# A change to a kernel

A Trainium2 kernel in raw Bass. Each change is traced through the code before it is run; then its result is given, and at the end why.

## The inputs

From the reference program:

~~~python
kernel_name = 'mk_seq_postln_d2_jaxref_r8_59ee39'
~~~

The reference program's inputs, by name, type and shape:

~~~text
L0_attn_x: float32 [16, 256, 256]
L0_attn_W_in: float32 [256, 1312]
L0_attn_A_log: float32 [64]
L0_attn_dt_bias: float32 [64]
L0_attn_B_norm_bias: float32 [1, 64]
L0_attn_C_norm_bias: float32 [1, 64]
L0_attn_W_out: float32 [512, 256]
L0_ffn_wq_gate: int32 [704, 256]
L0_ffn_s_gate: float32 [704]
L0_ffn_wq_up: int32 [704, 256]
L0_ffn_s_up: float32 [704]
L0_ffn_wq_down: int32 [256, 704]
L0_ffn_s_down: float32 [256]
L1_attn_w_qkv: float32 [768, 256]
L1_attn_w_swiglu: float32 [2048, 256]
L1_attn_w_out: float32 [256, 1024]
L1_ffn_W_up: float32 [16, 448, 256]
L1_ffn_W_gate: float32 [16, 448, 256]
L1_ffn_W_down: float32 [16, 256, 448]
L1_ffn_gate_inp: float32 [16, 256]
~~~

## The kernel

This version passes the check below. Parts that the changes do not touch are left out, as marked.

~~~python
from contextlib import ExitStack
import numpy as np
import concourse.bass as bass
from concourse import mybir
F32 = mybir.dt.float32
BF16 = mybir.dt.bfloat16
I32 = mybir.dt.int32
U32 = mybir.dt.uint32
ALU = mybir.AluOpType
ACT = mybir.ActivationFunctionType
AX_X = mybir.AxisListType.X
P = 128
T = 256
NT = T // P
D = 256
DC = D // P
DI = 512
H = 64
HD = DI // H
N = 64
REST = 2 * N + 2 * H + N // 2
LV = 7
# ... lines 23 to 26 left out
NE = 16
TOPK = 4
# ... lines 29 to 39 left out
DVE_A, DVE_B = 20, 16
SUFFIX, PREFIX, STRICT, ONES, SHIFT, EDGE, IDENT = range(LV, LV + 7)
MASK0 = LV + 7
def constant_matrices():
    r, c = np.arange(P)[:, None], np.arange(P)[None, :]
    m = np.zeros((P, MASK0 + LV, P), np.float32)
    for k in range(LV):
# ... lines 47 to 50 left out
        m[:, MASK0 + k] = same & ~right_r & right_c
    m[:, SUFFIX] = r > c
    m[:, PREFIX] = r <= c
    m[:, STRICT] = r < c
    m[:, ONES] = 1
    m[:, SHIFT] = r == c + 1
# ... lines 57 to 59 left out
def tile_count(tokens):
    most = (tokens * TOPK + NE * (P - 1) + NE - 1) // P
    return -(-most // UN) * UN
class Signal:
    def __init__(self, sem, per):
        self.sem, self.per = sem, per
    def at(self, s, k=None):
        return s * self.per + (self.per if k is None else k)
# ... lines 68 to 73 left out
        self.eng, self.sem = eng, sem
# ... lines 75 to 77 left out
    def __init__(self, eng, sem, per):
        self.eng, self.sem, self.per, self.k, self.s = eng, sem, per, 0, 0
    def start(self, s):
        self.s, self.k = s, 0
    def go_on(self, s):
        self.s = s
    def step(self, ins):
        self.k += 1
        ins.then_inc(self.sem, 1)
        self.eng.wait_ge(self.sem, self.s * self.per + self.k)
    def end(self):
        assert self.k == self.per, (self.k, self.per)
def spread(ap, axis, n):
    a = ap.unsqueeze(axis)
    shape = list(a.shape)
# ... lines 93 to 100 stand in the diff
    def one_round(i):
        for name in ORDER:
            s = i + SHIFT_OF[name[0]]
            whole, _, k = name.partition(".")
            if whole in pieces and (not isinstance(i, int) or 0 <= s < nseq):
                pieces[whole](s, *([int(k)] if k else []))
    first, end = 3, max(3, nseq - 1)
    for i in range(-1, first):
        one_round(i)
    if end > first:
        with eng.Fori(first, end) as i:
            one_round(i)
    for i in range(end, nseq + 3):
        one_round(i)
def build(nc, ins, out):
    nseq = ins["x"].shape[0] // T
    ntok = nseq * T
# ... lines 118 to 123 left out
    with ExitStack() as whole:
# ... lines 125 to 127 left out
        layers_block(nc, ins, nseq, cap, ident, small, base, meta_dram, x3_dram)
        experts_block(nc, ins, ntok, cap, ntile, ident, small, base, meta_dram, x3_dram, yk_dram)
        combine_block(nc, nseq, x3_dram, yk_dram, out)
SM_P, SM_E, SM_DST, SM_TRI, SM_I = 0, 1, 1 + NE, 1 + NE + NT * TOPK, 1 + NE + NT * TOPK + NE * NE
def small_constants(ntile):
# ... lines 133 to 138 left out
    s[:, SM_TRI:SM_I] = np.tril(np.ones((NE, NE))).reshape(1, -1)
    s[:, SM_I:] = np.arange(ntile)
    return s
def layers_block(nc, ins, nseq, cap, ident, small, base, meta_dram, x3_dram):
    with ExitStack() as ctx:
        def sb(name, shape, dt=F32):
            return ctx.enter_context(nc.sbuf_tensor(name, shape, dt))
        def sig(name, per):
            return Signal(ctx.enter_context(nc.semaphore(name)), per)
        const = sb("const", [P, MASK0 + LV, P])
# ... lines 149 to 159 left out
        dt_bias = sb("dt_bias", [P, H])
        neg_a = sb("neg_a", [P, H])
        bc_bias = sb("bc_bias", [P, 2, N])
# ... lines 163 to 167 left out
        vl = sb("vl", [P, NT, 2 * H])
        eu = sb("eu", [P, NT, 2 * H])
        rec = sb("rec", [P, NT, 2 * H])
        lnw = sb("lnw", [P, NT, H])
        dt = sb("dt", [P, NT, H])
        d_a = sb("d_a", [P, NT, H])
        ld = sb("ld", [P, NT, H])
        q = sb("q", [P, NT, H])
        g = sb("g", [P, NT, H])
        coef = sb("coef", [P, NT, H])
        dtm = sb("dtm", [P, NT])
        power = sb("power", [P, 4])
        dth = sb("dth", [P, NT, N // 2])
        bcn = sb("bcn", [P, NT, 2, N])
        bct = sb("bct", [P, NT, 2, N])
        bcu = sb("bcu", [P, NT, 2, N])
        bcr = sb("bcr", [P, NT, 2, N])
        ssq = sb("ssq", [P, NT, 2])
        ang = sb("ang", [P, NT, 2, N // 2])
        turns = sb("turns", [P, NT, 2, N // 2])
        cs = sb("cs", [P, NT, 2, N // 2])
        cb = sb("cb", [P, NT])
        bcT = sb("bcT", [N, NT, 2, P])
        decay = sb("decay", [P, LV + 1, NT, H])
        masked = sb("masked", [P, NT, LV, P])
        cb_all = sb("cb_all", [P, NT + 1, P])
# ... lines 194 to 211 left out
        x2n = sb("x2n", [P, NT, D])
        sq_b = sb("sq_b", [P, D])
        scales = sb("scales", [P, 2 * NT])
        qk_ss = sb("qk_ss", [P, NT, 2])
        eq = sb("eq", [P, NT, D])
        wv = sb("wv", [P, NT, 2, D])
        den = sb("den", [P, NT, D])
        yc = sb("yc", [P, NT, D])
        x3 = sb("x3", [P, NT, D])
        x3T = sb("x3T", [P, DC, T])
        logits = sb("logits", [P, NT, NE])
        top = sb("top", [P, NT, 8])
        topi = sb("topi", [P, NT, 8], U32)
        topf = sb("topf", [P, NT, TOPK])
        ez = sb("ez", [P, NT, TOPK])
# ... lines 227 to 233 stand in the diff
        dst = sb("dst", [P, NT, TOPK])
        tok = sb("tok", [P, NT])
        meta = sb("meta", [P, NT, TOPK, 4], U32)
        padding = sb("padding", [P, cap // P, 4], U32)
        pa = ctx.enter_context(nc.psum_tensor("pa", [P, 4, 512], F32))
        pb = ctx.enter_context(nc.psum_tensor("pb", [P, 4, 512], F32))
        ident = ident[:, :]
        def mat(k):
            return const[:, k, :]
        loads = [(const[:, :, :], ins["matrices"]), (ident, ins["matrices"][:, IDENT, :]), (small[:, :], ins["small"]),
                 (w_in[:, :, :], ins["w_in"].rearrange("(c p) n -> p c n", p=P)),
                 (dt_bias[:, :], ins["dt_bias"]), (neg_a[:, :], ins["a_log"]),
                 (bc_bias[:, :, :], ins["bc_bias"]),
                 (w_out[:, :, :], ins["w_out"].rearrange("(c p) n -> p c n", p=P))]
        loads_b = [(w_gate[:, :, :].bitcast(I32), ins["w_gate"].rearrange("(c p) n -> p c n", p=P)),
# ... lines 249 to 288 left out
        masked_ready = sig("masked_ready", 2 * NT)
        cb_copied = sig("cb_copied", 1)
        xg_ready = sig("xg_ready", 1)
        u_ready = sig("u_ready", LV + 1)
        level_done = sig("level_done", LV + 1)
        v_scaled = sig("v_scaled", LV + 1)
        y_added = sig("y_added", LV + 2)
# ... lines 296 to 307 left out
        dve_a = sig("dve_a", DVE_A)
        x1_transposed = sig("x1_transposed", 1)
        x1T_ready = sig("x1T_ready", 1)
        ffn_projected = sig("ffn_projected", FJ)
        ffn_silu = sig("ffn_silu", FJ)
        ffn_h = sig("ffn_h", FJ)
        ffn_out = sig("ffn_out", 1)
        x2_ready = sig("x2_ready", NT)
        x2n_ready = sig("x2n_ready", NT)
        x2_transposed = sig("x2_transposed", 1)
        x2T_ready = sig("x2T_ready", 1)
        qk_projected = sig("qk_projected", NT)
        v_projected = sig("v_projected", 1)
        qk_ss_ready = sig("qk_ss_ready", NT * 2)
        qk_rms_ready = sig("qk_rms_ready", 1)
# ... lines 323 to 329 stand in the diff
        sw_projected = sig("sw_projected", SJ)
        sw_silu = sig("sw_silu", SJ)
        sw_h = sig("sw_h", SJ)
        sw_out = sig("sw_out", NT)
        x3_ready = sig("x3_ready", NT)
        x3_transposed = sig("x3_transposed", 1)
        x3T_ready = sig("x3T_ready", 1)
        logits_done = sig("logits_done", 1)
        logits_copied = sig("logits_copied", 1)
        gap_ready = sig("gap_ready", 1)
        top_exp = sig("top_exp", 1)
        chosen_ready = sig("chosen_ready", 1)
        counted = sig("counted", 1)
        meta_ready = sig("meta_ready", 1)
        x3_stored = sig("x3_stored", 16)
        meta_stored = sig("meta_stored", 16 * NT * TOPK)
        dve_b = sig("dve_b", DVE_B)
        block = ctx.enter_context(nc.Block())
        @block.sync
        def _(sp):
# ... lines 350 to 372 left out
            run_skewed(sp, nseq, {"N0": load_x, "F1": load_rows, "C7": store_x3})
            sp.wait_ge(x3_stored.sem, x3_stored.at(nseq - 1))
        @block.tensor
        def _(pe):
            mm = nc.tensor.matmul
            pe_carrier = Carrier(pe, pe_waited)
            def project(s, first, width, bank, done):
                for t in range(NT):
                    for c in range(DC):
                        last = mm(pa[:, bank + t, 0:width], xT[:, c, t * P:(t + 1) * P],
                                  w_in[:, c, first:first + width], start=c == 0, stop=c == DC - 1)
                    last.then_inc(done.sem, 1)
            def f1(s):
                if isinstance(s, int) and s == 0:
                    pe.wait_ge(setup_loaded.sem, setup_loaded.at(0))
                pe.wait_ge(xT_in.sem, xT_in.at(s))
                if later(s):
                    pe.wait_ge(ynT_ready.sem, ynT_ready.before(s))
                project(s, 2 * DI, REST, 0, rest_projected)
            def f2(s):
                if later(s):
                    pe.wait_ge(norm1[0].sem, norm1[0].before(s))
                project(s, DI, DI, 2, x_projected)
            def f3(s):
                pe.wait_ge(rest_copied.sem, rest_copied.at(s))
                project(s, 0, DI, 0, z_projected)
# ... lines 399 to 411 stand in the diff
                for k in range(LV):
                    mm(pa[:, k // 4, k % 4 * P:(k % 4 + 1) * P], mat(k), d_a[:, :, :].rearrange("p t h -> p (t h)"),
                       start=True, stop=True)
                mm(pa[:, 1, 3 * P:3 * P + H], mat(SUFFIX), d_a[:, 0, :], start=True, stop=True)
                mm(pa[:, 1, 3 * P + H:4 * P], mat(PREFIX), d_a[:, 1, :], start=True, stop=True
                   ).then_inc(decay_sums.sem, 1)
            def a3(s):
                pe.wait_ge(roped.sem, roped.at(s))
                pe.wait_ge(xs_ready.sem, xs_ready.at(s))
                pe_carrier.take()
                for t in range(NT):
                    for m in range(2):
                        last = nc.tensor.transpose(pa[0:N, 3, (2 * t + m) * P:(2 * t + m + 1) * P],
                                                   bcr[:, t, m, :], ident)
                last.then_inc(bc_transposed.sem, 1)
            def a3_late(s):
                pe.wait_ge(bcT_ready.sem, bcT_ready.at(s))
                pe.wait_ge(g_ready.sem, g_ready.at(s))
                for n, (tb, tc) in enumerate(((0, 0), (1, 1), (0, 1))):
                    last = mm(pa[:, 2, n * P:(n + 1) * P], bcT[:, tb, 0, :], bcT[:, tc, 1, :], start=True, stop=True)
                last.then_inc(cb_ready.sem, 1)
            def a4(s, k):
                if k == 0:
                    pe.wait_ge(decay_ready.sem, decay_ready.at(s))
                    pe.wait_ge(masked_ready.sem, masked_ready.at(s, NT))
                    pe.wait_ge(cb_copied.sem, cb_copied.at(s))
                elif k == 2:
                    pe.wait_ge(masked_ready.sem, masked_ready.at(s))
# ... lines 440 to 442 left out
                if k < LV:
                    for t in range(NT):
                        last = mm(pa[:, 2 * (k % 2) + t, :], masked[:, t, k, :], u[:, k % US, t, :],
                                  start=True, stop=True)
                else:
                    last = mm(pa[:, 2 * (k % 2) + 1, :], cb_all[:, 2, :], u[:, k % US, 0, :], start=True, stop=True)
                last.then_inc(level_done.sem, 1)
            def a5(s):
                for t in range(NT):
                    pe.wait_ge(yn_ready.sem, yn_ready.at(s, t + 1))
                    for c in range(DI // P):
                        last = nc.tensor.transpose(pa[:, t, c * P:(c + 1) * P], y[:, t, c * P:(c + 1) * P], ident)
                    last.then_inc(yn_transposed.sem, 1)
            def a6(s):
                for t in range(NT):
                    pe.wait_ge(ynT_ready.sem, ynT_ready.at(s, t + 1))
                    for c in range(DI // P):
                        last = mm(pa[:, 2, t * D:(t + 1) * D], ynT[:, t, c, :], w_out[:, c, :],
# ... lines 461 to 465 left out
            def transposes(rows, ready, done, s, bank=0):
                pe.wait_ge(ready.sem, ready.at(s))
                for c in range(DC):
                    for t in range(NT):
                        last = nc.tensor.transpose(pb[:, bank, c * T + t * P:c * T + (t + 1) * P],
# ... lines 471 to 474 left out
            def b1(s, j):
# ... lines 476 to 480 left out
                for w, weight in enumerate((w_gate, w_up)):
                    for c in range(DC):
                        last = mm(pb[0:rows, 1 + j % 2, w * T:(w + 1) * T], weight[:, c, j * P:j * P + rows],
                                  x1T[:, c, :], start=c == 0, stop=c == DC - 1)
                last.then_inc(ffn_projected.sem, 1)
            def b2(s):
# ... lines 487 to 489 left out
                for t in range(NT):
                    for j in range(FJ):
                        if t == 0 and j == FJ - 1:
                            pe.wait_ge(ffn_h.sem, ffn_h.at(s))
                        rows = min(P, FH - j * P)
                        last = mm(pb[:, 3, t * D:(t + 1) * D], hT[0:rows, j, t * P:(t + 1) * P], w_down[0:rows, j, :],
                                  start=j == 0, stop=j == FJ - 1)
                last.then_inc(ffn_out.sem, 1)
            def b3_first(s):
                transposes(x2n, x2n_ready, x2_transposed, s)
            def b3(s):
                pe.wait_ge(x2T_ready.sem, x2T_ready.at(s))
                for t in range(NT):
                    for c in range(DC):
                        last = mm(pb[:, 1 + t, :], x1T[:, c, t * P:(t + 1) * P], w_qkv[:, c, 0:2 * D],
                                  start=c == 0, stop=c == DC - 1)
                    last.then_inc(qk_projected.sem, 1)
                for t in range(NT):
                    for c in range(DC):
# ... lines 509 to 524 stand in the diff
                if j == 0:
                    pe.wait_ge(ycT_ready.sem, ycT_ready.at(s))
                if j >= 2:
                    pe.wait_ge(sw_h.sem, sw_h.at(s, j - 1))
                for w in range(2):
                    for c in range(DC):
                        o = (1 - w) * SH + j * P
                        last = mm(pb[:, 1 + j % 2, w * T:(w + 1) * T], w_sw[:, c, o:o + P], x1T[:, c, :],
                                  start=c == 0, stop=c == DC - 1)
                last.then_inc(sw_projected.sem, 1)
            def b6(s, t):
                for j in range(SJ):
                    if t == 0 and j in (0, SJ - 1):
                        pe.wait_ge(sw_h.sem, sw_h.at(s, SJ if j else SJ - 1))
                    last = mm(pb[:, 3, t * D:(t + 1) * D], hT[:, j, t * P:(t + 1) * P], w_so[:, j, :],
                              start=j == 0, stop=j == SJ - 1)
                last.then_inc(sw_out.sem, 1)
            def c7(s):
                transposes(x3, x3_ready, x3_transposed, s, 3)
            def c7_late(s):
                pe.wait_ge(x3T_ready.sem, x3T_ready.at(s))
                for t in range(NT):
                    for c in range(DC):
                        last = mm(pb[:, 3, t * NE:(t + 1) * NE], x3T[:, c, t * P:(t + 1) * P], w_route[:, c, :],
                                  start=c == 0, stop=c == DC - 1)
# ... lines 550 to 560 stand in the diff
                                  "B3": b3, "B4": b4, "B5T": b5_first, "B5": b5, "B6": b6, "C7": c7, "C7L": c7_late, "C8": c8})
        @block.scalar
        def _(act):
            act_f = nc.scalar.activation
            act.wait_ge(setup_loaded.sem, setup_loaded.at(0))
            act_f(neg_a[:, :], neg_a[:, :], ACT.Exp).then_inc(a_exp.sem, 1)
            def f1(s):
                for t in range(NT):
                    act.wait_ge(rest_projected.sem, rest_projected.at(s, t + 1))
                    act_f(rest[:, t, :], pa[:, t, 0:REST], ACT.Copy).then_inc(rest_copied.sem, 1)
            def f2(s):
                act.wait_ge(v_ready.sem, v_ready.at(s))
                act_f(eu[:, :, :], vl[:, :, :], ACT.Exp).then_inc(eu_ready.sem, 1)
            def f4(s, k):
                if k == 0:
                    act.wait_ge(w_ready.sem, w_ready.at(s))
                    act_f(lnw[:, :, :], vl[:, :, 0:H], ACT.Ln).then_inc(ln_ready.sem, 1)
                if k != 1:
                    return
                for t in range(NT):
                    act.wait_ge(x_projected.sem, x_projected.at(s, t + 1))
                    act_f(xs[:, t, :], pa[:, 2 + t, :], ACT.Silu).then_inc(xs_ready.sem, 1)
            def f3(s):
                for t in range(NT):
                    act.wait_ge(z_projected.sem, z_projected.at(s, t + 1))
                    act_f(zs[:, t, :], pa[:, t, :], ACT.Silu).then_inc(zs_ready.sem, 1)
            def a2(s):
                act.wait_ge(ang_ready.sem, ang_ready.at(s))
                act_f(cs[:, :, :, :], ang[:, :, :, :], ACT.Sin).then_inc(sin_ready.sem, 1)
            def a2_late(s):
                act.wait_ge(decay_sums.sem, decay_sums.at(s))
                act_f(decay[:, :, :, :].rearrange("p k t h -> p (k t h)"),
                      pa[:, 0:2, :].rearrange("p b n -> p (b n)"), ACT.Exp).then_inc(decay_ready.sem, 1)
            def a3(s):
                act.wait_ge(bc_transposed.sem, bc_transposed.at(s))
                act_f(bcT[:, :, :, :].rearrange("n t m l -> n (t m l)"), pa[0:N, 3, :], ACT.Copy
                      ).then_inc(bcT_ready.sem, 1)
            def a3_late(s):
                act.wait_ge(cb_ready.sem, cb_ready.at(s))
                act_f(cb_all[:, :, :].rearrange("p a b -> p (a b)"), pa[:, 2, 0:3 * P], ACT.Copy
                      ).then_inc(cb_copied.sem, 1)
            def a5(s):
# ... lines 603 to 606 left out
                for t in range(NT):
                    act.wait_ge(yn_transposed.sem, yn_transposed.at(s, t + 1))
                    act_f(ynT[:, t, :, :].rearrange("p c l -> p (c l)"), pa[:, t, :], ACT.Copy
# ... lines 610 to 612 left out
            def transposed(done, ready, s, to=x1T, bank=0):
                act.wait_ge(done.sem, done.at(s))
                act_f(to[:, :, :].rearrange("p c t -> p (c t)"), pb[:, bank, :], ACT.Copy).then_inc(ready.sem, 1)
            def b1_first(s):
                transposed(x1_transposed, x1T_ready, s)
            def b1(s, j):
# ... lines 619 to 622 left out
                act_f(sg[0:rows, j % 2, :], pb[0:rows, 1 + j % 2, 0:T], ACT.Silu,
# ... lines 624 to 626 left out
            def b3(s):
                for t in range(NT):
                    act.wait_ge(qk_projected.sem, qk_projected.at(s, t + 1))
                    for m in range(2):
                        act_f(sq_b[:, :], pb[:, 1 + t, m * D:(m + 1) * D], ACT.Square,
# ... lines 632 to 634 left out
                for t in range(NT):
                    act_f(wv[:, t, 0, :], pb[:, 1 + t, D:2 * D], ACT.Exp, scale=qk_ss[:, t, 1:2]
                          ).then_inc(k_exp.sem, 1)
                for t in range(NT):
                    act_f(eq[:, t, :], pb[:, 1 + t, 0:D], ACT.Exp, scale=qk_ss[:, t, 0:1]).then_inc(q_exp.sem, 1)
            def b5_first(s):
                transposed(yc_transposed, ycT_ready, s)
            def b5(s, j):
# ... lines 643 to 645 left out
                act_f(sg[:, j % 2, :], pb[:, 1 + j % 2, 0:T], ACT.Silu).then_inc(sw_silu.sem, 1)
            def c7(s):
                transposed(x3_transposed, x3T_ready, s, x3T, 3)
            def c7_late(s):
                act.wait_ge(logits_done.sem, logits_done.at(s))
                act_f(logits[:, :, :].rearrange("p t e -> p (t e)"), pb[:, 3, 0:NT * NE], ACT.Copy
# ... lines 652 to 655 left out
            run_skewed(act, nseq, {"F1": f1, "F2": f2, "F3": f3, "F4": f4, "A2": a2, "A2L": a2_late, "A3": a3,
                                   "A3L": a3_late, "A5": a5, "B1T": b1_first, "B1": b1, "B3T": b3_first, "B3": b3, "B5T": b5_first,
                                   "B5": b5, "C7": c7, "C7L": c7_late, "C8": c8})
        @block.gpsimd
        def _(pool):
# ... lines 661 to 679 left out
            def f1(s):
                pa_.start(s)
                pool.wait_ge(bc_squares.sem, bc_squares.at(s))
                root_mean(pa_, ssq[:, :, :].rearrange("p t m -> p (t m)"), N, 1e-6).then_inc(bc_rms.sem, 1)
            def a5(s):
# ... lines 685 to 687 left out
            def a6(s):
                deviation(pa_, norm1, mv1, s)
                pa_.end()
            def b2(s):
# ... lines 692 to 696 left out
                                                 ALU.mult, ALU.add))
                nc.gpsimd.tensor_tensor(scales[:, :], scales[:, :], power[:, :], ALU.pow).then_inc(norm2[1].sem, 1)
            def b3(s):
                pool.wait_ge(qk_ss_ready.sem, qk_ss_ready.at(s))
                pb_.step(root_mean(pb_, qk_ss[:, :, :].rearrange("p t m -> p (t m)"), D, RMS_EPS))
                carrier.take()
                nc.gpsimd.tensor_scalar(qk_ss[:, :, 0:1], qk_ss[:, :, 0:1], -1.0, None, ALU.mult
                                        ).then_inc(qk_rms_ready.sem, 1)
            def a2(s):
                pool.wait_ge(g_ready.sem, g_ready.at(s))
                pool.wait_ge(xs_ready.sem, xs_ready.at(s))
                nc.gpsimd.tensor_tensor(heads(xg[:, :, :]), heads(xs[:, :, :]), spread(g[:, :, :], 3, HD), ALU.mult
                                        ).then_inc(xg_ready.sem, 1)
                pool.wait_ge(coef_ready.sem, coef_ready.at(s))
                nc.gpsimd.tensor_tensor(heads(y[:, :, :]), heads(xs[:, :, :]), spread(coef[:, :, :], 3, HD), ALU.mult
# ... lines 712 to 722 stand in the diff
                pool.wait_ge(y_added.sem, y_added.at(s, k + 1))
                nc.gpsimd.tensor_tensor(y[:, first:NT, :], y[:, first:NT, :], v[:, k % 2, first:NT, :], ALU.add
                                        ).then_inc(y_added.sem, 1)
            def b6(s, t):
                if t < NT - 1:
                    return
                deviation(pb_, norm3, mv2, s)
                pb_.end()
            def d8(s):
                if isinstance(s, int) and s == 0:
                    pool.wait_ge(padding_stored.sem, padding_stored.at(0))
                pool.wait_ge(meta_ready.sem, meta_ready.at(s))
                carrier.take()
                for t in range(NT):
                    for j in range(TOPK):
# ... lines 738 to 745 stand in the diff
            vec = nc.vector
            carrier = Carrier(dve, dve_waited)
            ca = Chain(dve, dve_a.sem, DVE_A)
            cb_ = Chain(dve, dve_b.sem, DVE_B)
            dve.wait_ge(setup_loaded.sem, setup_loaded.at(0))
# ... lines 751 to 756 stand in the diff
            for t in range(NT):
                last = vec.tensor_scalar(tok[:, t:t + 1], small[:, SM_P:SM_P + 1], float(t * P), None, ALU.add)
            last.then_inc(setup_done.sem, 1)
            dve.wait_ge(setup_done.sem, setup_done.at(0))
            def b_and_c():
                return rest[:, :, 0:2 * N].rearrange("p t (m n) -> p t m n", n=N)
            def f1(s):
                ca.start(s)
                dve.wait_ge(rest_copied.sem, rest_copied.at(s))
                o = 2 * N
                ca.step(vec.tensor_tensor(vl[:, :, 0:H], rest[:, :, o:o + H], spread(dt_bias[:, :], 1, NT), ALU.add))
                vec.tensor_scalar(vl[:, :, H:2 * H], rest[:, :, o + H:o + 2 * H], -1.0, None, ALU.mult)
                vec.tensor_scalar(vl[:, :, 0:H], vl[:, :, 0:H], 0.0, -9.3, ALU.min, ALU.max).then_inc(v_ready.sem, 1)
                bc = b_and_c()
                ca.step(vec.tensor_tensor(bct[:, :, :, :], bc, bc, ALU.mult))
                vec.tensor_reduce(ssq[:, :, :], bct[:, :, :, :], AX_X, ALU.add).then_inc(bc_squares.sem, 1)
# ... lines 773 to 775 left out
            def f4(s, k):
                if k == 0:
                    dve.wait_ge(bc_rms.sem, bc_rms.at(s))
                    ca.step(vec.tensor_tensor(bcn[:, :, :, :], b_and_c(), spread(ssq[:, :, :], 3, N), ALU.mult))
                    ca.step(vec.tensor_tensor(bcn[:, :, :, :], bcn[:, :, :, :], spread(bc_bias[:, :, :], 1, NT),
                                              ALU.mult))
                    dve.wait_ge(w_ready.sem, w_ready.at(s))
                    vec.tensor_scalar(rec[:, :, 0:H], vl[:, :, 0:H], -1.0, None, ALU.add)
                    ca.step(vec.tensor_copy(rec[:, :, H:2 * H], vl[:, :, H:2 * H]))
# ... lines 785 to 789 left out
                ca.step(vec.tensor_tensor(dt[:, :, :], eu[:, :, 0:H], rec[:, :, 0:H], ALU.mult))
# ... lines 791 to 793 left out
                vec.tensor_tensor(d_a[:, :, :], dt[:, :, :], spread(neg_a[:, :], 1, NT), ALU.mult)
                vec.tensor_tensor(ld[:, :, :], dt[:, :, :], rec[:, :, H:2 * H], ALU.mult)
                ca.step(vec.tensor_reduce(dtm[:, :], dt[:, :, :], AX_X, ALU.add))
                vec.tensor_tensor(q[:, :, :], dt[:, :, :], ld[:, :, :], ALU.subtract)
                for t in range(NT):
                    last = vec.tensor_scalar(dth[:, t, :], rest[:, t, REST - N // 2:REST], dtm[:, t:t + 1], 1.0 / H,
                                             ALU.mult, ALU.mult)
                last.then_inc(steps_ready.sem, 1)
            def a2(s):
                ca.go_on(s)
                dve.wait_ge(shifted.sem, shifted.at(s))
                cum = pa[:, 2, 2 * H:2 * H + N].rearrange("p (t n) -> p t n", t=NT)
# ... lines 806 to 815 left out
                vec.tensor_tensor(g[:, :, :], ld[:, :, :], pa[:, 2, 0:2 * H].rearrange("p (t h) -> p t h", t=NT),
                                  ALU.add).then_inc(g_ready.sem, 1)
                dve.wait_ge(sin_ready.sem, sin_ready.at(s))
                half = N // 2
                def halves(ap):
                    return ap.rearrange("p t m (f n) -> p t (m f) n", n=half)
                vec.tensor_tensor(halves(bct[:, :, :, :]), halves(bcn[:, :, :, :]), spread(cs[:, :, 0, :], 2, 4), ALU.mult)
                ca.step(vec.tensor_tensor(halves(bcu[:, :, :, :]), halves(bcn[:, :, :, :]), spread(cs[:, :, 1, :], 2, 4),
                                          ALU.mult))
                vec.tensor_tensor(bcr[:, :, :, 0:half], bct[:, :, :, 0:half], bcu[:, :, :, half:N], ALU.add)
                vec.tensor_tensor(bcr[:, :, :, half:N], bct[:, :, :, half:N], bcu[:, :, :, 0:half], ALU.subtract
# ... lines 827 to 829 left out
                ca.step(vec.tensor_reduce(cb[:, :], bct[:, :, 0, :], AX_X, ALU.add))
                vec.tensor_tensor(coef[:, :, :], ld[:, :, :], spread(cb[:, :], 2, H), ALU.mult
# ... lines 832 to 835 left out
            def decayed(s, k):
                tiles = NT if k < LV else 1
                if k >= US:
                    dve.wait_ge(level_done.sem, level_done.at(s, k - US + 1))
                vec.tensor_tensor(heads(u[:, k % US, 0:tiles, :]), heads(xg[:, 0:tiles, :]),
                                  spread(decay[:, k, 0:tiles, :], 3, HD), ALU.mult).then_inc(u_ready.sem, 1)
            def a4(s, k):
                first = 0 if k < LV else 1
# ... lines 844 to 847 left out
                vec.tensor_tensor(heads(v[:, k % 2, first:NT, :]), heads(pa[:, b + first:b + NT, :]),
                                  spread(decay[:, k, first:NT, :], 3, HD), ALU.mult).then_inc(v_scaled.sem, 1)
            def a5(s):
# ... lines 851 to 855 left out
            def a6(s):
# ... lines 857 to 859 left out
                ca.step(vec.tensor_tensor(r1[:, :, :], x_row[:, :, :], pa[:, 2, :].rearrange("p (t d) -> p t d", t=NT),
# ... lines 861 to 865 left out
                if isinstance(s, int) and s == 0:
# ... lines 867 to 876 left out
                    vec.tensor_tensor(w_down[:, 0:FJ - 1, :], w_down[:, 0:FJ - 1, :], spread(s_down[:, :], 1, FJ - 1),
# ... lines 878 to 894 left out
            def b1(s, j):
                rows = min(P, FH - j * P)
                dve.wait_ge(ffn_silu.sem, ffn_silu.at(s, j + 1))
                vec.scalar_tensor_tensor(hT[0:rows, j, :], pb[0:rows, 1 + j % 2, T:2 * T], s_gu[0:rows, 1, j:j + 1],
                                         sg[0:rows, j % 2, :], ALU.mult, ALU.mult).then_inc(ffn_h.sem, 1)
            def b2(s):
                cb_.start(s)
                dve.wait_ge(ffn_out.sem, ffn_out.at(s))
                dve.wait_ge(x1_ready.sem, x1_ready.at(s))
                cb_.step(vec.tensor_tensor(r2[:, :, :], pb[:, 3, :].rearrange("p (t d) -> p t d", t=NT), x1[:, :, :],
                                           ALU.add))
                statistics(cb_, r2, st2, mv2, norm2)
            def b2_late(s):
                dve.wait_ge(norm2[1].sem, norm2[1].at(s))
                for o, to, done in ((NT, x2n, x2n_ready), (0, x2, x2_ready)):
                    for t in range(NT):
                        vec.tensor_scalar(to[:, t, :], r2[:, t, :], mv2[:, t, 0:1], scales[:, o + t:o + t + 1],
                                          ALU.subtract, ALU.mult).then_inc(done.sem, 1)
            def b3(s):
                dve.wait_ge(v_projected.sem, v_projected.at(s))
                for t in range(NT):
# ... lines 916 to 930 stand in the diff
                                  ).then_inc(sw_h.sem, 1)
            def b6(s, t):
                if t < NT - 1:
                    return
                dve.wait_ge(sw_out.sem, sw_out.at(s))
                cb_.step(vec.scalar_tensor_tensor(r2[:, :, :], x2[:, :, :], 2.0,
                                                  pb[:, 3, :].rearrange("p (t d) -> p t d", t=NT), ALU.mult, ALU.add))
                if later(s):
                    dve.wait_ge(x3_stored.sem, x3_stored.before(s))
                layer_norm(cb_, s, r2, st2, mv2, norm3, x3, x3_ready)
            def c7_late(s):
                cb_.go_on(s)
                dve.wait_ge(logits_copied.sem, logits_copied.at(s))
                carrier.take()
                for t in range(NT):
                    last = vec.max(top[:, t, :], logits[:, t, :])
                cb_.step(last)
                carrier.take()
                for t in range(NT):
                    vec.max_index(topi[:, t, :], top[:, t, :], logits[:, t, :])
                vec.tensor_tensor(ez[:, :, :], top[:, :, 0:TOPK], top[:, :, 0:1].broadcast_to([P, NT, TOPK]),
                                  ALU.subtract).then_inc(gap_ready.sem, 1)
                dve.wait_ge(gap_ready.sem, gap_ready.at(s))
                cb_.step(vec.tensor_copy(topf[:, :, :], topi[:, :, 0:TOPK]))
                for t in range(NT):
# ... lines 956 to 963 stand in the diff
                cb_.step(vec.tensor_reduce(esum[:, :], ez[:, :, :], AX_X, ALU.add))
                cb_.step(vec.reciprocal(esum[:, :], esum[:, :]))
                if later(s):
                    dve.wait_ge(meta_stored.sem, meta_stored.before(s))
                vec.tensor_tensor(meta[:, :, :, 2].bitcast(F32), ez[:, :, :], spread(esum[:, :], 2, TOPK), ALU.mult)
                vec.tensor_copy(meta[:, :, :, 0], dst[:, :, :])
                cb_.step(vec.tensor_copy(meta[:, :, :, 1], spread(tok[:, :], 2, TOPK)))
                vec.tensor_scalar(dst[:, :, :], dst[:, :, :], float(T * TOPK), None, ALU.add)
                vec.tensor_scalar(tok[:, :], tok[:, :], float(T), None, ALU.add)
                dve.wait_ge(counted.sem, counted.at(s))
                cb_.step(vec.tensor_tensor(pos[:, :, :], pb[:, 3, 0:NT * NE].rearrange("p (t e) -> p t e", t=NT),
                                           spread(base[:, :], 1, NT), ALU.add))
                vec.tensor_tensor(base[:, :], base[:, :], pb[:, 3, NT * NE:(NT + 1) * NE], ALU.add)
                for t in range(NT):
                    last = vec.tensor_tensor(hot_pos[:, t, :, :], hot[:, t, :, :], spread(pos[:, t, :], 1, TOPK), ALU.mult)
                cb_.step(last)
                cb_.step(vec.tensor_reduce(slot_f[:, :, :], hot_pos[:, :, :, :], AX_X, ALU.add))
# ... lines 981 to 984 left out
                cb_.end()
            run_skewed(dve, nseq, {"F1": f1, "F2": f2, "F4": f4, "A2": a2, "A2L": a2_late, "AU": decayed, "A4": a4, "A5": a5,
                                   "A6": a6, "B1": b1, "B2": b2, "B2L": b2_late, "B3": b3, "B4": b4, "B5": b5,
                                   "B6": b6, "C7L": c7_late, "C8": c8})
def heads(ap):
    return ap.rearrange("p t (h d) -> p t h d", d=HD)
def experts_block(nc, ins, ntok, cap, ntile, ident, small, base, meta_dram, x3_dram, yk_dram):
# ... lines 992 to 994 left out
    with ExitStack() as ctx:
        def sb(name, shape, dt=F32):
            return ctx.enter_context(nc.sbuf_tensor(name, shape, dt))
        def sig(name, per):
            return Signal(ctx.enter_context(nc.semaphore(name)), per)
# ... lines 1000 to 1021 left out
        py = ctx.enter_context(nc.psum_tensor("py", [P, 512], F32))
# ... lines 1023 to 1043 left out
        def piece_views(e, k):
            if k < 2 * DC:
                return P, EH, lambda part: w_ug[:, e, part, k // 2, k % 2 * EH:(k % 2 + 1) * EH]
            j = (k - 2 * DC) * EJ // 2
            return EC, EJ // 2 * D, lambda part: w_dn[:, e, part, j:j + EJ // 2, :].rearrange("p j d -> p (j d)")
# ... lines 1049 to 1097 left out
            def step(r, m):
                parts(r, m, 4, run=load_meta)
                pieces_of(r, m, load_piece, SS)
            steps(sp, step, -1, ntile)
        @block.tensor
        def _(pe):
            mm = nc.tensor.matmul
# ... lines 1105 to 1112 left out
            def up_gate(r, m):
# ... lines 1114 to 1120 left out
                for w in range(2):
                    n = 0
                    for c in range(DC):
                        for xp, wp in ((0, 0), (0, 1), (1, 0)):
                            last = mm(pu[:, 2 * b + w, 0:EH], xh[:, b, xp, c, :],
# ... lines 1126 to 1138 left out
            def down(r, m):
# ... lines 1140 to 1146 left out
                for j in range(EJ):
                    for hp, wp in ((0, 0), (0, 1), (1, 0)):
                        last = mm(py[:, 0:D], hh[:, b, hp, j, :], w_dn[:, bass.ds(e, 1), wp, j, :],
# ... lines 1150 to 1153 left out
            def step(r, m):
                parts(r, m, 0, run=up_gate)
                parts(r, m, -1, run=transpose_h)
                parts(r, m, 1, run=transpose_x)
                parts(r, m, -2, run=down)
            steps(pe, step, -1, ntile + 2)
        @block.scalar
        def _(act):
            act_f = nc.scalar.activation
            def high(e, k):
                n = e * pieces + k
                rows, width, part = piece_views(e, k)
                act.wait_ge(piece_in[n % SS].sem, piece_in[n % SS].at(n // SS))
                act_f(part(0), stage[0:rows, n % SS, 0:width], ACT.Copy).then_inc(high_done.sem, 1)
# ... lines 1168 to 1187 left out
            def step(r, m):
                pieces_of(r, m, high)
                parts(r, m, -1, run=h_part)
                parts(r, m, 1, run=x_part)
                parts(r, m, 0, run=gate_part)
            steps(act, step, -1, ntile + 2)
        @block.vector
        def _(dve):
# ... lines 1196 to 1201 left out
            chain.step(vec.tensor_tensor(tri[:, :, :], small[:, SM_TRI:SM_I].rearrange("p (a b) -> p a b", a=NE),
                                         spread(tiles_of[:, :], 1, NE), ALU.mult))
            chain.step(vec.tensor_reduce(upto[:, :], tri[:, :, :], AX_X, ALU.add))
            number = small[0:1, SM_I:SM_I + ntile]
            chain.step(vec.tensor_tensor(passed[:, :, :], spread(upto[0:1, :], 1, ntile), spread(number, 2, NE), ALU.is_le))
            chain.step(vec.tensor_reduce(tile_e[:, :], passed[:, :, :], AX_X, ALU.add))
            chain.step(vec.tensor_tensor(passed[:, :, :], passed[:, :, :], spread(tiles_of[0:1, :], 1, ntile), ALU.mult))
            chain.step(vec.tensor_reduce(tile_o[:, :], passed[:, :, :], AX_X, ALU.add))
# ... lines 1210 to 1215 left out
            def low(e, k):
                n = e * pieces + k
                rows, width, part = piece_views(e, k)
                dve.wait_ge(high_done.sem, n + 1)
                vec.tensor_tensor(part(1), stage[0:rows, n % SS, 0:width], part(0), ALU.subtract
# ... lines 1221 to 1247 left out
            def step(r, m):
                pieces_of(r, m, low)
                parts(r, m, -1, run=h_part)
                parts(r, m, 1, run=x_part)
                parts(r, m, 0, run=hidden)
                parts(r, m, -2, run=y_part)
# ... lines 1254 to 1275 left out
            def step(r, m):
                parts(r, m, -3, run=scatter)
                parts(r, m, 3, run=gather)
# ... lines 1279 to 1283 left out
def combine_block(nc, nseq, x3_dram, yk_dram, out):
    CS = 4 if nseq % 4 == 0 else 1
    with ExitStack() as ctx:
        def sb(name, shape, dt=F32):
            return ctx.enter_context(nc.sbuf_tensor(name, shape, dt))
        def sig(name, per):
            return Signal(ctx.enter_context(nc.semaphore(name)), per)
# ... lines 1291 to 1307 left out
        def sequences(eng, run):
            for i in range(min(2 * CS, nseq)):
                run(i, i % CS, i // CS)
            if nseq > 2 * CS:
                with eng.Fori(2, nseq // CS) as r:
# ... lines 1313 to 1325 left out
        def _(pool):
# ... lines 1327 to 1329 left out
            def deviation(i, m, r):
# ... lines 1331 to 1335 left out
                nc.gpsimd.tensor_tensor(mv[:, m, :, 1:2], mv[:, m, :, 1:2], spread(power[:, :], 1, NT), ALU.pow
# ... lines 1337 to 1339 left out
        def _(dve):
# ... lines 1341 to 1343 left out
            def sums(i, m, r):
# ... lines 1345 to 1368 left out
            def step(i, m, r):
                sums(i, m, r)
                if later(i):
                    norm(i - 1, (m - 1) % CS, r + (m - 1) // CS)
            sequences(dve, step)
            norm(nseq - 1, CS - 1, nseq // CS - 1)
        @block.scalar
        def _(act):
# ... lines 1377 to 1381 left out
            for m in range(CS):
                act.wait_ge(stored[m].sem, stored[m].at(nseq // CS - 1))
def host_arrays(i):
# ... lines 1385 to 1389 left out
    return {
        "x": x, "xT": x.T,
        "w_in": a("L0_attn_W_in"), "w_out": a("L0_attn_W_out"),
        "a_log": np.broadcast_to(a("L0_attn_A_log"), (P, H)),
        "dt_bias": np.broadcast_to(a("L0_attn_dt_bias"), (P, H)),
        "bc_bias": np.broadcast_to(np.concatenate([a("L0_attn_B_norm_bias"), a("L0_attn_C_norm_bias")], 0), (P, 2, N)),
# ... lines 1396 to 1415 left out
~~~

## The check

Each version is built for the chip and then run in the instruction-level simulator with its race detector on. The run must end, and the outputs must be finite and agree with the reference within bounds. A version can fail by a data race, a semaphore race, a deadlock, NaN or inf, wrong values, a read of memory that it has not written, or a refusal by the build. The simulator fills memory that was never written with NaN and refuses most reads of bytes that still belong to an earlier tile. The race detector takes semaphore waits and drains, with what follows from them, as order. Queue order serves between TensorE's matmuls and transposes, except in the row-tile case below; on another engine it does not order a compute instruction's write after an earlier compute instruction's read, whatever the distance. It also counts as data races, when nothing orders them, two engines on one PSUM bank and 32-partition quadrant, reads included; two matmuls from different row tiles of one tiling mode into one bank and quadrant; and two Pool instructions in which different Q7 cores both read or both write the same 16 partitions, the cores being counted from each operand's start partition. A wait on an engine's compute instruction covers its earlier compute instructions. Most reads of SBUF or PSUM bytes last written under another tensor's name are refused, padding included.

## Change 1, to the kernel above

~~~diff
--- before.py
+++ after.py
@@ -93,8 +93,8 @@
     shape[axis] = n
     return a.broadcast_to(shape)
 ORDER = (["F1", "D8", "F2", "B1T", "F4.0", "C7", "B1.0", "C7L", "B1.1", "F4.1", "B1.2", "F4.2", "B1.3", "B1.4"]
-         + ["C8", "B1.5", "A2", "B2", "F3", "N0", "A3", "B2L", "B3T", "A2L", "AU.0", "AU.1", "AU.2", "AU.3", "A3L", "B3"]
-         + ["A4.0", "A4.1", "B4", "A4.2", "AU.4", "A4.3", "AU.5", "B5T", "B5.0", "B5.1", "A4.4", "AU.6"]
+         + ["C8", "B1.5", "A2", "B2", "F3", "N0", "A3", "B2L", "B3T", "A2L", "AU.0", "AU.1", "AU.2", "AU.3", "A3L", "B3", "A3M"]
+         + ["A4.0", "A4.1", "B4.0", "B4.1", "A4.2", "AU.4", "A4.3", "AU.5", "B5T", "B5.0", "B5.1", "A4.4", "AU.6"]
          + ["B5.2", "A4.5", "AU.7", "B5.3", "A4.6", "B5.4", "A4.7", "B5.5", "B5.6", "B5.7", "B6.0", "A5", "B6.1", "A6"])
 SHIFT_OF = {"N": 1, "F": 0, "A": 0, "B": -1, "C": -2, "D": -3}
 def run_skewed(eng, nseq, pieces):
@@ -227,7 +227,8 @@
         esum = sb("esum", [P, NT])
         hot = sb("hot", [P, NT, TOPK, NE])
         hot_pos = sb("hot_pos", [P, NT, TOPK, NE])
-        chosen = sb("chosen", [P, NT, NE])
+        chosen = sb("chosen", [P, NT, NE], BF16)
+        count_mats = sb("count_mats", [P, 2, P], BF16)
         pos = sb("pos", [P, NT, NE])
         slot_f = sb("slot_f", [P, NT, TOPK])
         slot = sb("slot", [P, NT, TOPK], U32)
@@ -323,7 +324,8 @@
         k_exp = sig("k_exp", NT)
         q_exp = sig("q_exp", NT)
         wv_ready = sig("wv_ready", NT)
-        cumulated = sig("cumulated", NT)
+        w_cumulated = sig("w_cumulated", 1)
+        v_cumulated = sig("v_cumulated", 1)
         yc_ready = sig("yc_ready", 1)
         yc_transposed = sig("yc_transposed", 1)
         ycT_ready = sig("ycT_ready", 1)
@@ -399,13 +401,11 @@
             def a2(s):
                 pe.wait_ge(steps_ready.sem, steps_ready.at(s))
                 pe.wait_ge(xs_ready.sem, xs_ready.at(s, 1))
-                mm(pa[:, 2, 0:H], mat(SHIFT), q[:, 0, :], start=True, stop=False)
+                mm(pa[:, 2, 0:2 * H], mat(SHIFT), q[:, :, :].rearrange("p t h -> p (t h)"), start=True, stop=False)
                 mm(pa[:, 2, 0:H], mat(EDGE), q[:, 1, :], start=False, stop=True)
-                mm(pa[:, 2, H:2 * H], mat(SHIFT), q[:, 1, :], start=True, stop=True)
                 o = 2 * H
-                mm(pa[:, 2, o:o + N // 2], mat(PREFIX), dth[:, 0, :], start=True, stop=True)
+                mm(pa[:, 2, o:o + N], mat(PREFIX), dth[:, :, :].rearrange("p t n -> p (t n)"), start=True, stop=False)
                 o += N // 2
-                mm(pa[:, 2, o:o + N // 2], mat(PREFIX), dth[:, 1, :], start=True, stop=False)
                 mm(pa[:, 2, o:o + N // 2], mat(ONES), dth[:, 0, :], start=False, stop=True).then_inc(shifted.sem, 1)
             def a2_late(s):
                 pe.wait_ge(zs_ready.sem, zs_ready.at(s))
@@ -509,16 +509,15 @@
                         last = mm(pb[:, 3, t * D:(t + 1) * D], x1T[:, c, t * P:(t + 1) * P], w_qkv[:, c, 2 * D:3 * D],
                                   start=c == 0, stop=c == DC - 1)
                 last.then_inc(v_projected.sem, 1)
-            def b4(s):
-                pe.wait_ge(q_exp.sem, q_exp.at(s))
-                for t in range(NT):
-                    pe.wait_ge(wv_ready.sem, wv_ready.at(s, t + 1))
-                    rhs = wv[:, t, :, :].rearrange("p a d -> p (a d)")
-                    last = mm(pb[:, 1 + t, :], mat(PREFIX), rhs, start=True, stop=t == 0)
-                    if t == 1:
-                        last = mm(pb[:, 1 + t, :], mat(ONES), wv[:, 0, :, :].rearrange("p a d -> p (a d)"),
-                                  start=False, stop=True)
-                    last.then_inc(cumulated.sem, 1)
+            def b4(s, part):
+                if part == 0:
+                    pe.wait_ge(q_exp.sem, q_exp.at(s))
+                else:
+                    pe.wait_ge(wv_ready.sem, wv_ready.at(s))
+                mm(pb[:, 1 + part, 0:D], mat(PREFIX), wv[:, 0, part, :], start=True, stop=True)
+                mm(pb[:, 1 + part, D:2 * D], mat(PREFIX), wv[:, 1, part, :], start=True, stop=False)
+                last = mm(pb[:, 1 + part, D:2 * D], mat(ONES), wv[:, 0, part, :], start=False, stop=True)
+                last.then_inc((v_cumulated if part else w_cumulated).sem, 1)
             def b5_first(s):
                 transposes(yc, yc_ready, yc_transposed, s)
             def b5(s, j):
@@ -550,11 +549,12 @@
                 last.then_inc(logits_done.sem, 1)
             def c8(s):
                 pe.wait_ge(chosen_ready.sem, chosen_ready.at(s))
-                mm(pb[:, 3, 0:NE], mat(STRICT), chosen[:, 0, :], start=True, stop=True)
-                mm(pb[:, 3, NE:2 * NE], mat(STRICT), chosen[:, 1, :], start=True, stop=False)
-                mm(pb[:, 3, NE:2 * NE], mat(ONES), chosen[:, 0, :], start=False, stop=True)
-                mm(pb[:, 3, 2 * NE:3 * NE], mat(ONES), chosen[:, 0, :], start=True, stop=False)
-                mm(pb[:, 3, 2 * NE:3 * NE], mat(ONES), chosen[:, 1, :], start=False, stop=True
+                strict, ones = count_mats[:, 0, :], count_mats[:, 1, :]
+                mm(pb[:, 3, 0:NE], strict, chosen[:, 0, :], start=True, stop=True)
+                mm(pb[:, 3, NE:2 * NE], strict, chosen[:, 1, :], start=True, stop=False)
+                mm(pb[:, 3, NE:2 * NE], ones, chosen[:, 0, :], start=False, stop=True)
+                mm(pb[:, 3, 2 * NE:3 * NE], ones, chosen[:, 0, :], start=True, stop=False)
+                mm(pb[:, 3, 2 * NE:3 * NE], ones, chosen[:, 1, :], start=False, stop=True
                    ).then_inc(counted.sem, 1)
             run_skewed(pe, nseq, {"F1": f1, "F2": f2, "F3": f3, "A2": a2, "A2L": a2_late, "A3": a3, "A3L": a3_late,
                                   "A4": a4, "A5": a5, "A6": a6, "B1T": b1_first, "B1": b1, "B2": b2, "B3T": b3_first,
@@ -712,11 +712,14 @@
                                         ).then_inc(y_added.sem, 1)
             def a3_late(s):
                 pool.wait_ge(cb_copied.sem, cb_copied.at(s))
-                for k0, k1 in ((0, 2), (2, LV)):
-                    for t in range(NT):
-                        nc.gpsimd.tensor_tensor(masked[:, t, k0:k1, :], spread(cb_all[:, t, :], 1, k1 - k0),
-                                                const[:, MASK0 + k0:MASK0 + k1, :], ALU.mult
-                                                ).then_inc(masked_ready.sem, 1)
+                mask(s, 0, 2)
+            def a3_rest(s):
+                mask(s, 2, LV)
+            def mask(s, k0, k1):
+                for t in range(NT):
+                    nc.gpsimd.tensor_tensor(masked[:, t, k0:k1, :], spread(cb_all[:, t, :], 1, k1 - k0),
+                                            const[:, MASK0 + k0:MASK0 + k1, :], ALU.mult
+                                            ).then_inc(masked_ready.sem, 1)
             def a4(s, k):
                 first = 0 if k < LV else 1
                 pool.wait_ge(v_scaled.sem, v_scaled.at(s, k + 1))
@@ -738,8 +741,8 @@
                         nc.gpsimd.indirect_dma_start(
                             out=meta_dram, out_offset=bass.IndirectOffsetOnAxis(ap=slot[:, t, j:j + 1], axis=0),
                             in_=meta[:, t, j, :], in_offset=None).then_inc(meta_stored.sem, 16)
-            run_skewed(pool, nseq, {"F1": f1, "A2": a2, "A3L": a3_late, "A4": a4, "A5": a5, "A6": a6, "B2": b2, "B3": b3,
-                                    "B6": b6, "D8": d8})
+            run_skewed(pool, nseq, {"F1": f1, "A2": a2, "A3L": a3_late, "A3M": a3_rest, "A4": a4, "A5": a5, "A6": a6, "B2": b2,
+                                    "B3": b3, "B6": b6, "D8": d8})
             pool.wait_ge(meta_stored.sem, meta_stored.at(nseq - 1))
         @block.vector
         def _(dve):
@@ -751,6 +754,7 @@
             dve.wait_ge(a_exp.sem, a_exp.at(0))
             vec.tensor_scalar(neg_a[:, :], neg_a[:, :], -1.0, None, ALU.mult)
             vec.tensor_scalar(bc_bias[:, 1, :], bc_bias[:, 1, :], float(N) ** -0.5, None, ALU.mult)
+            vec.tensor_copy(count_mats[:, :, :], const[:, STRICT:ONES + 1, :])
             vec.memset(base[:, :], 0.0)
             vec.memset(meta[:, :, :, :], 0)
             vec.tensor_copy(dst[:, :, :].rearrange("p t j -> p (t j)"), small[:, SM_DST:SM_TRI])
@@ -916,15 +920,18 @@
                     dve.wait_ge(k_exp.sem, k_exp.at(s, t + 1))
                     vec.tensor_tensor(wv[:, t, 1, :], wv[:, t, 0, :], pb[:, 3, t * D:(t + 1) * D], ALU.mult
                                       ).then_inc(wv_ready.sem, 1)
-            def b4(s):
+            def b4(s, part):
+                if part == 1:
+                    dve.wait_ge(v_cumulated.sem, v_cumulated.at(s))
+                    vec.tensor_tensor(yc[:, :, :], den[:, :, :], pb[:, 2, :].rearrange("p (t d) -> p t d", t=NT), ALU.mult
+                                      ).then_inc(yc_ready.sem, 1)
+                    return
                 dve.wait_ge(q_exp.sem, q_exp.at(s))
                 cb_.step(vec.tensor_scalar(eq[:, :, :], eq[:, :, :], 1.0, None, ALU.add))
-                dve.wait_ge(cumulated.sem, cumulated.at(s))
-                cb_.step(vec.scalar_tensor_tensor(den[:, :, :], pb[:, 1:1 + NT, 0:D], 1e-6, eq[:, :, :],
+                dve.wait_ge(w_cumulated.sem, w_cumulated.at(s))
+                cb_.step(vec.scalar_tensor_tensor(den[:, :, :], pb[:, 1, :].rearrange("p (t d) -> p t d", t=NT), 1e-6, eq[:, :, :],
                                                   ALU.add, ALU.mult))
                 cb_.step(vec.reciprocal(den[:, :, :], den[:, :, :]))
-                vec.tensor_tensor(yc[:, :, :], den[:, :, :], pb[:, 1:1 + NT, D:2 * D], ALU.mult
-                                  ).then_inc(yc_ready.sem, 1)
             def b5(s, j):
                 dve.wait_ge(sw_silu.sem, sw_silu.at(s, j + 1))
                 vec.tensor_tensor(hT[:, j, :], pb[:, 1 + j % 2, T:2 * T], sg[:, j % 2, :], ALU.mult
@@ -956,8 +963,9 @@
                     last = vec.tensor_tensor(hot[:, t, :, :], spread(small[:, SM_E:SM_DST], 1, TOPK),
                                              spread(topf[:, t, :], 2, NE), ALU.is_equal)
                 cb_.step(last)
-                vec.tensor_reduce(chosen[:, :, :], hot[:, :, :, :].rearrange("p t j e -> p t e j"), AX_X, ALU.add
-                                  ).then_inc(chosen_ready.sem, 1)
+                with nc.allow_low_precision(reason="sums of at most one one are exact"):
+                    vec.tensor_reduce(chosen[:, :, :], hot[:, :, :, :].rearrange("p t j e -> p t e j"), AX_X, ALU.add
+                                      ).then_inc(chosen_ready.sem, 1)
             def c8(s):
                 cb_.go_on(s)
                 dve.wait_ge(top_exp.sem, top_exp.at(s))
~~~

### Trace

1. The diff, hunk by hunk.
- `ORDER`: "A3M" is added after "B3"; "B4" becomes "B4.0", "B4.1".
- `chosen` becomes BF16; new `count_mats` [P, 2, P] BF16, 512 bytes per partition.
- `cumulated` is replaced by `w_cumulated` and `v_cumulated`, each per 1.
- PE `a2`: six matmuls into `pa` bank 2 become four, with wider outputs.
- PE `b4(s, part)`: bank 1 holds part 0 of both tiles, bank 2 holds part 1; the waits are split by part.
- PE `c8`: the stationary operands come from `count_mats`.
- Pool: `a3_late` is split; masks 2..7 move to `a3_rest`, after `b3`.
- DVE setup: copy of `const[:, STRICT:ONES + 1, :]` into `count_mats`.
- DVE `b4` is split and reads whole banks.
- The `chosen` reduce is placed under `allow_low_precision`.

2. PE `a2`, written-bits. The Trainium skill, page "PSUM — Partial Sum Buffer", states that a first matmul clears the bits of the bank and sets them on its own columns, and that a later matmul without the flag adds where the bit is set.
- mm1, start: columns 0:128, SHIFT times `q` flattened (t h), so tile 0 lands in 0:64 and tile 1 in 64:128.
- mm2, no start: columns 0:64, bits set, adds EDGE·q[1]. This equals the old result.
- mm3, start: `o` = 128, columns 128:192, `dth` flattened to 2×32 = 64 columns. The bits on 0:128 are cleared, the data stays, and no later matmul adds there.
- mm4: `o` = 160, columns 160:192, bits set by mm3, adds ONES·dth[0] to tile 1.
DVE reads `pa[:, 2, 128:192]` and `0:128` after `shifted`, still raised by the last matmul. No wait was removed. How the check treats a group whose `stop` covers only part of its columns is not printed, and the same page gives `last_mm` no effect.

3. PE `b4`, part 0, writes to bank 1. Earlier users of bank 1 are ACT `b3`: Square, Exp into `wv[:, t, 0, :]` with `k_exp`, then Exp into `eq` with `q_exp`. Does part 0 read `wv[:, t, 0, :]` unordered, now that `wv_ready` is not awaited? It waits `q_exp.at(s)` = 2s+2 (2 at s=0, 4 at s=1), the last ACT instruction of `b3`. A wait covers that engine's earlier instructions, so both `wv[:, t, 0, :]` writes and all ACT reads of banks 1 and 2 are ordered. DVE `b3` reads `wv[:, t, 0, :]` at the same time, a read against a read in SBUF, and touches bank 3 only.

4. Bits and values in `b4`. Columns 0:256 take PREFIX·wv[0]; columns 256:512 take PREFIX·wv[1] with start, then ONES·wv[0] adds on set bits. The layout is (t d), matching `rearrange("p (t d) -> p t d", t=NT)` on DVE. The old `den` read columns 0:D (part 0) of both banks and `yc` read D:2D (part 1). The new reads take bank 1 for part 0 and bank 2 for part 1: the same quantities.

5. Part 1 writes bank 2 after `wv_ready.at(s)` = 2s+2, both DVE writes of `wv[:, t, 1, :]`. ACT's reads of bank 2 were covered by the `q_exp` wait PE already passed in part 0. Does PE collide with DVE? DVE part 0 reads bank 1 after `w_cumulated.at(s)` = s+1 while PE writes bank 2, a different bank. DVE part 1 reads bank 2 after `v_cumulated.at(s)` = s+1. Each semaphore gets one increment per sequence, from one engine.

6. Reuse of banks 1 and 2. PE `b5` writes them after `ycT_ready`, which follows `yc_transposed`, then `yc_ready`, raised by DVE part 1, the last DVE reader. The `den` read in part 1 follows `cb_.step(vec.reciprocal(...))`. The three `cb_` steps remain, so `DVE_B` = 16 still holds. The `chosen` reduce was never a step.

7. Next-sequence writes to `wv`, `eq`, `den`. ACT `b3(s+1)` follows `qk_projected(s+1)`, a PE instruction after `b4(s)`, so PE's reads of `wv` are covered. PE reached it after waiting on `yc_ready` of s, which covers DVE's reads of `eq` and `wv`. DVE's write of `wv[:, t, 1, :]` follows `v_projected(s+1)`. The write of `den` at s+1 after the `yc` read at s follows `q_exp(s+1)`, itself downstream of `yc_ready(s)`.

8. `run_skewed` with "B4.0": `partition(".")` gives `whole` = "B4", k = 0, and only PE and DVE list "B4"; both take `part`. "A3M" has shift 0 and exists on Pool alone.

9. Pool split. `masked_ready` (per 4) gets 2 increments in `a3_late` and 2 in `a3_rest`, in the old order. PE waits 4s+2 at k=0 and 4s+4 at k=2. `a3_rest` has no wait of its own: Pool passed `cb_copied.at(s)` in `a3_late` of the same round, which orders its read of `cb_all`. Its write of `masked[:, t, 2:7, :]` against PE `a4(s-1)` is ordered by the same wait, since `cb_copied(s)` follows `cb_ready(s)`, a later matmul.

10. Can ACT overwrite `cb_all` for s+1 before `a3_rest(s)` reads it? ACT waits `cb_ready(s+1)`, issued by PE after `a4(s, 2)` waited `masked_ready.at(s)` = 4s+4. That wait closes it.

11. Deadlock? Pool `a3_rest(s)` now sits behind `b3(s-1)`, which waits `qk_ss_ready` from ACT `b3`, which waits `qk_projected` from PE `b3`. PE `b3` stands before "A4.2" in `ORDER` and needs nothing from `a3_rest`. At round 0 `b3` is skipped (s = -1); at round nseq `a3_rest` is skipped. No cycle forms.

12. Pool core rule. The new neighbours are `b3`'s `tensor_scalar` on `qk_ss`, `a4`'s add on `y` and the mask products. All operands start at partition 0 and span 128, so each core keeps its own 16 partitions, and the buffers are disjoint.

13. `count_mats`. STRICT = 9, ONES = 10, so the slice 9:11 is [P, 2, P], matching. It is written by DVE after `setup_loaded.at(0)`, which gates the `const` load, and before `setup_done`. PE first reads it in `c8(0)` after `chosen_ready.at(0)`, a later DVE instruction, which covers the copy. Zeros and ones are exact in BF16. Both matmul operands are BF16, the output is fp32 PSUM, and counts up to 256 are exact.

14. `chosen` in BF16. Each element sums four one-hot values, at most 4, exact. The low-precision check is addressed by the `allow_low_precision` block around the reduce. The only printed reader is PE `c8`. SBUF grows by 512 − 64 = 448 bytes; the total cannot be formed from the printed lines. One semaphore is added net.

15. Weighing. No printed line leaves an access unordered, counts agree, and the PSUM groups give the old values. The riskiest new access is PE part 0 reading `wv[:, t, 0, :]` without `wv_ready`, closed by `pe.wait_ge(q_exp.sem, q_exp.at(s))`. The residual risks are the check's handling of the widened groups in `a2` and the semaphore or space budget, none of them printed. The forecast is a pass.

Verdict before the run: it passes the check (chance of passing: 80 in 100).

### Result

The version passed the check. It also gave the right result on a Trainium2 chip.

## Why change 1 passed

A near version failed with a data race:

~~~text
PsumBankConflict: PSUM bank conflict (core 0): DVE READ(pb) and the earlier PE WRITE(pb) both use PSUM bank 5, partitions 0-31, and nothing orders them: the earlier instruction is PE instruction #155 and engine DVE is only synchronized with PE instructions through #154.
Prior Instruction I-372 :  PE Matmult wait:S[wv_ready]>=2 out=[dt.float32@pb_set+768:[[2048, 128], [1, 256]]] in=[dt.float32@wv_set+256:[[1024, 128], [1, 256]], dt.float32@const_set+1024:[[2688, 128], [1, 128]]] start_tensor_calc=True stop_tensor_calc=True tile_size=(128, 128) tile_position=(0, 0) 
[cut]
~~~

From that version to this one:

~~~diff
--- before.py
+++ after.py
@@ -515,8 +515,7 @@
                 else:
                     pe.wait_ge(wv_ready.sem, wv_ready.at(s))
-                o = part * D
-                mm(pb[:, 1, o:o + D], mat(PREFIX), wv[:, 0, part, :], start=True, stop=True)
-                mm(pb[:, 2, o:o + D], mat(PREFIX), wv[:, 1, part, :], start=True, stop=False)
-                last = mm(pb[:, 2, o:o + D], mat(ONES), wv[:, 0, part, :], start=False, stop=True)
+                mm(pb[:, 1 + part, 0:D], mat(PREFIX), wv[:, 0, part, :], start=True, stop=True)
+                mm(pb[:, 1 + part, D:2 * D], mat(PREFIX), wv[:, 1, part, :], start=True, stop=False)
+                last = mm(pb[:, 1 + part, D:2 * D], mat(ONES), wv[:, 0, part, :], start=False, stop=True)
                 last.then_inc((v_cumulated if part else w_cumulated).sem, 1)
             def b5_first(s):
@@ -925,5 +924,5 @@
                 if part == 1:
                     dve.wait_ge(v_cumulated.sem, v_cumulated.at(s))
-                    vec.tensor_tensor(yc[:, :, :], den[:, :, :], pb[:, 1:1 + NT, D:2 * D], ALU.mult
+                    vec.tensor_tensor(yc[:, :, :], den[:, :, :], pb[:, 2, :].rearrange("p (t d) -> p t d", t=NT), ALU.mult
                                       ).then_inc(yc_ready.sem, 1)
                     return
@@ -931,5 +930,5 @@
                 cb_.step(vec.tensor_scalar(eq[:, :, :], eq[:, :, :], 1.0, None, ALU.add))
                 dve.wait_ge(w_cumulated.sem, w_cumulated.at(s))
-                cb_.step(vec.scalar_tensor_tensor(den[:, :, :], pb[:, 1:1 + NT, 0:D], 1e-6, eq[:, :, :],
+                cb_.step(vec.scalar_tensor_tensor(den[:, :, :], pb[:, 1, :].rearrange("p (t d) -> p t d", t=NT), 1e-6, eq[:, :, :],
                                                   ALU.add, ALU.mult))
                 cb_.step(vec.reciprocal(den[:, :, :], den[:, :, :]))
~~~

The exposed place is the split of `b4`. DVE reads part 0 after `w_cumulated`, while PE goes on to part 1, gated only by `wv_ready`. Nothing orders the two, so they must use different banks. `mm(pb[:, 1 + part, 0:D], ...)` and its two companions put part 0 wholly in bank 1 and part 1 wholly in bank 2; DVE reads `pb[:, 1, :]` for `den`, and `pb[:, 2, :]` only after `v_cumulated`.

The near version split by columns, `o = part * D`, so both parts shared banks 1 and 2. The message names the write: I-372, `wait:S[wv_ready]>=2`, offset 768 = 512 + 256, which is `pb[:, 1, o:o + D]` with `o` = 256; input offset 256 is `wv[:, 0, 1, :]`. The printed text names only a DVE read of `pb`; it is likely the `den` read of `pb[:, 1:1 + NT, 0:D]`, with instruction #154 the matmul that raises `w_cumulated`.

The rule, in the message and in the Trainium skill, page "PSUM — Partial Sum Buffer": two engines on one bank and quadrant need ordering even at disjoint columns. The starting kernel read the same ranges, but after `cumulated.at(s)`, which covered every `b4` matmul. The near version on a chip: not run.

The trace in hindsight. Step 5 decided it: "DVE part 0 reads bank 1 ... while PE writes bank 2, a different bank". 

Step 15 ranked PE's read of `wv[:, t, 0, :]` as riskiest; the near run points to the bank split instead.

Step 13 assumed a BF16 `count_mats` with BF16 `chosen` builds, and step 14 left SBUF unsummed and limited itself to the printed readers of `chosen`. The pass settles these, along with step 15's doubts on the widened `a2` groups and the semaphore and space budget.

To carry over. When a matmul stage is split so that another engine reads the first part while TensorE writes the second, check that the two parts sit in different PSUM banks, or that a wait orders them; disjoint columns of one bank and quadrant still conflict.
